# A change to a kernel

A Trainium2 kernel in raw Bass. Each change is traced through the code before it is run; then its result is given, and at the end why.

## The inputs

From the reference program:

~~~python
kernel_name = 'mk_adj_resnorm_d1_adj_64_a9d521'
_drawn_inputs = setup_inputs
def setup_inputs(seed: int = 0):
    np.random.seed(seed)
    _w = jnp.asarray
    def _rec_inputs():
        import jax
        import jax.numpy as jnp
        _gk = jax.random.key(seed)
        x = -9.806e-05 + 1 * jax.random.normal(jax.random.fold_in(_gk, 1), (8192, 64), jnp.float32)
        _a = jax.random.bernoulli(jax.random.fold_in(_gk, 2), 0.000976562, (8192, 8192))
        adj = _a.astype(jnp.int32)
        return x, adj
    x, adj = _rec_inputs()
    def _L0_gnn_setup():
        import jax, jax.numpy as jnp
        import numpy as np
        ALPHA = 0.2
        NEG_BIG = -9000000000000000.0
        key = jax.random.key(seed)
        k1, k2, k3, k4, k5 = jax.random.split(key, 5)
        N, M, F_in, F_out = (8192, 8192, 64, 64)
        item_embs = jax.random.normal(k1, (N, F_in), dtype=jnp.float32)
        entity_embs = jax.random.normal(k2, (M, F_in), dtype=jnp.float32)
        adj = jax.random.randint(k3, (N, M), 0, 2, dtype=jnp.int32)
        W = jax.random.normal(k4, (F_in, F_out), dtype=jnp.float32)
        a = jax.random.normal(k5, (2 * F_out, 1), dtype=jnp.float32)
        return {'item_embs': item_embs, 'entity_embs': entity_embs, 'adj': adj, 'W': W, 'a': a}
    _L0_gnn_all = _L0_gnn_setup()
    _L0_gnn_in = {k: v for k, v in _L0_gnn_all.items() if k in ('entity_embs', 'W', 'a', )}
    del _L0_gnn_all
    return {
        "x": x,
        "adj": adj,
        "L0_gnn_entity_embs": _L0_gnn_in["entity_embs"],
        "L0_gnn_W": _L0_gnn_in["W"],
        "L0_gnn_a": _L0_gnn_in["a"],
    }
def setup_inputs(seed=0):
    import zlib
    import numpy as np
    out = dict(_drawn_inputs(seed))
    spreads = {}
    factors = {}
    for name, (base, spread) in spreads.items():
        noise = np.random.default_rng([zlib.crc32(name.encode()), seed]).standard_normal(out[name].shape)
        drawn = base * np.exp(spread * noise) if base else spread * noise
        out[name] = jnp.asarray(drawn.astype(out[name].dtype))
    for name, factor in factors.items():
        out[name] = (out[name] * factor).astype(out[name].dtype)
    return out
~~~

## The kernel

This version passes the check below. Parts that the changes do not touch are left out, as marked.

~~~python
import concourse.bass as bass
from concourse import mybir
from contextlib import ExitStack
def gat_resnorm_kernel(
    nc: bass.Bass,
    x: bass.AP,
    adj: bass.AP,
    ent: bass.AP,
    w: bass.AP,
    a: bass.AP,
    out: bass.AP,
):
# ... lines 13 to 16 left out
    AX = mybir.AxisListType
    P = 128
    N, F = x.shape
    M = ent.shape[0]
    SB = 1024
    HB = SB // 2
    NB = SB // P
    HN = NB // 2
    NS = N // SB
    H = 2
    NU = NS * H
    NT = M // P
    UT = NT // H
    QC = 2048
    NC = M // QC
    UC = NC // H
    CT = QC // P
    HC = QC // 2
    SLOTS = 3
    G = 32
    ALPHA = 0.2
    LIFT = 2.0 ** 40
    UNIT = 2.0 ** -43
    NEAR = 2.0 ** -40
    EPS = 1e-5
# ... lines 42 to 47 stand in the diff
    ent_tiles = ent.rearrange("(t p) f -> p t f", p=P)
    ctx = ExitStack()
    with ctx:
        def sb(name, shape, dt):
            return ctx.enter_context(nc.sbuf_tensor(name, shape, dt))
        def pb(name, shape, dt):
            return ctx.enter_context(nc.psum_tensor(name, shape, dt))
        def sem(name):
            return ctx.enter_context(nc.semaphore(name))
        marks = [sb(f"marks{i}", [P, NB, QC], bf16) for i in range(SLOTS)]
        v_bcast = sb("v_bcast", [P, M], bf16)
        ent_sb = sb("ent_sb", [P, NT, F], fp32)
        probs = sb("probs", [P, RING, SB], fp32)
        w8_bcast = sb("w8_bcast", [P, 2, SB], fp32)
        w8_col = sb("w8_col", [P, N // P], fp32)
        w8_rows = sb("w8_rows", [N // P, P], fp32)
        shift_diag = sb("shift_diag", [P, 2, NB, P], bf16)
        hsum = sb("hsum", [P, HB], fp32)
        den_sb = sb("den_sb", [P, HB], fp32)
        x_now = sb("x_now", [P, NB, F], fp32)
        y_a = sb("y_a", [P, NB, F], fp32)
        y_b = sb("y_b", [P, NB, F], fp32)
        y_c = sb("y_c", [P, NB, F], fp32)
        h_first = sb("h_first", [P, NB, F], fp32)
        den_both = sb("den_both", [P, H, NB], fp32)
        weight = sb("weight", [P, H, NB], fp32)
        wd = sb("wd", [P, H, NB], fp32)
        wr = sb("wr", [P, H, NB, 1], fp32)
        e_low = sb("e_low", [P, 1, NB], fp32)
        e_diff = sb("e_diff", [P, H, NB], fp32)
        ident_f = sb("ident_f", [P, P], fp32)
        ident_b = sb("ident_b", [P, P], bf16)
        per_g = sb("per_g", [P, H], fp32)
# ... lines 81 to 93 stand in the diff
        g_a = sb("g_a", [P, NB], fp32)
        g_b = sb("g_b", [P, NB], fp32)
        e_a = sb("e_a", [P, NB, 1], fp32)
# ... lines 97 to 103 stand in the diff
        x_all = probs[:, RING // 2:RING, :].rearrange("p a n -> p (a n)").rearrange("p (n f) -> p n f", f=F)
        prod = marks[2][:, 0:HN, :].rearrange("p b m -> p (b m)").bitcast(fp32).rearrange("p (n f) -> p n f", f=F)
        early = marks[2][:, HN:NB, :].rearrange("p b m -> p (b m)").bitcast(fp32)
        w_in = early[0:F, 0:F]
        wT = early[0:F, 64:64 + F]
        a_in = early[0:F, 128:130]
        a_wide = early[0:F, 256:256 + 2 * P].rearrange("p (c n) -> p c n", c=2)
# ... lines 111 to 121 stand in the diff
        x_loaded = sem("x_loaded")
        ent_loaded = [sem(f"ent_loaded{c}") for c in range(NC)]
        v_step = sem("v_step")
        v_turned = sem("v_turned")
        v_rows_ready = sem("v_rows_ready")
        v_bcast_ps_ready = sem("v_bcast_ps_ready")
        v_bcast_ready = sem("v_bcast_ready")
        v_min_step = sem("v_min_step")
        v_min_ps_ready = sem("v_min_ps_ready")
        banks_flagged = sem("banks_flagged")
        act_cleaned = sem("act_cleaned")
        pool_const = sem("pool_const")
        pro_dve = sem("pro_dve")
        pro_pe = sem("pro_pe")
        cleaned = sem("cleaned")
        maxed = sem("maxed")
        w8_turned = sem("w8_turned")
        w8_rows_ready = sem("w8_rows_ready")
        w8_kept = sem("w8_kept")
# ... lines 141 to 147 stand in the diff
        copied = sem("copied")
        epi_ready = sem("epi_ready")
        first_read = sem("first_read")
        diff_step = sem("diff_step")
# ... lines 152 to 168 stand in the diff
        assert MAXES == UC * (HN * 2 + HN)
        def slot(g):
            return g % SLOTS
# ... lines 172 to 176 left out
        w8_kept_rows = nc.dram_tensor("w8_kept_rows", [N // P, P], fp32).ap()
        block = ctx.enter_context(nc.Block())
        @block.sync
        def _(sp):
# ... lines 181 to 186 left out
            sp.dma_start(x_all, x_rows).then_inc(x_all_loaded, 16)
            def load_w8(s):
                rows = w8_kept_rows[s * NB:(s + 1) * NB, :].rearrange("(o b) p -> o (b p)", o=1)
                sp.dma_start(w8_bcast[:, s % 2, :], rows.broadcast_to([P, SB])).then_inc(w8_ready[s % 2], 16)
            sp.wait_ge(w8_rows_ready, 2)
            sp.dma_start(w8_kept_rows, w8_rows[:, :]).then_inc(w8_kept, 16)
            sp.wait_ge(w8_kept, 16)
            for s in range(2):
# ... lines 195 to 206 stand in the diff
        def _(pool):
            def load_rows(g, pair):
                pool.dma_start(marks[slot(g)][:, 2 * pair:2 * pair + 2, :],
                               adj_rows[:, 2 * pair:2 * pair + 2, g * QC:(g + 1) * QC])\
                    .then_inc(adj_loaded[slot(g)][pair], 16)
            def load_columns(g, h, half):
                u, c = divmod(g, UC)
                s, side = divmod(u, H)
                at = (side * UC + c) * QC + h * HC
                rows = s * NB + half * HN
                pool.dma_start(marks[slot(g)][:, half * HN:(half + 1) * HN, h * HC:(h + 1) * HC],
                               adj_rows[:, rows:rows + HN, at:at + HC])\
                    .then_inc(adj_loaded[slot(g)][2 * h + half], 16)
            pool.memset(ident_f[:, :], 0.0).then_inc(pool_const, 1)
            pool.wait_ge(pool_const, 1)
            pool.affine_select(out=ident_f[:, :], in_=ident_f[:, :], compare_op=ALU.not_equal, fill=1.0,
                               base=0, pattern=[[-1, P]], channel_multiplier=1).then_inc(pool_const, 1)
            pool.memset(ones_f[:, :], 1.0).then_inc(pool_const, 1)
            pool.memset(mean_w, 1.0 / M).then_inc(pool_const, 1)
            pool.memset(minus_half[:, :, :], -0.5).then_inc(pool_const, 1)
            pool.memset(per_g[:, :], 0.0).then_inc(pool_const, 1)
            pool.wait_ge(pool_const, 6)
            for h in range(H):
# ... lines 230 to 238 stand in the diff
                    load_rows(g, pair)
# ... lines 240 to 319 stand in the diff
                g, b = divmod(q, NB)
                act.wait_ge(adj_loaded[slot(g)][b // 2], 16)
                piece = marks[slot(g)][:, b, :]
                nc.scalar.activation(piece, piece, ACT.Relu, scale=-1.0, bias=1.0).then_inc(act_cleaned, 1)
                act.wait_ge(act_cleaned, 2 * BY_ACT.index(q) + 1)
                nc.scalar.activation(piece, piece, ACT.Identity, bias=near_col[:, 0:1]).then_inc(act_cleaned, 1)
# ... lines 326 to 364 stand in the diff
                        if t == EXP_AT:
# ... lines 366 to 379 stand in the diff
        def _(dve):
# ... lines 381 to 387 stand in the diff
                ins = nc.vector.tensor_scalar(a_wide[:, c, :], ones_f[0:F, :], a_in[:, c:c + 1], None, ALU.mult)
            ins.then_inc(pro_dve, 1)
            dve.wait_ge(pro_pe, 1)
            nc.vector.tensor_copy(wT, misc_ps[0:F, 0:F]).then_inc(pro_dve, 1)
# ... lines 392 to 395 left out
            for c in range(NC + 1):
                tiles = slice(c * CT, (c + 1) * CT)
                if c < NC:
# ... lines 399 to 402 left out
                    nc.vector.tensor_reduce(v_col[:, tiles], prod[:, tiles, :], AX.X, ALU.add).then_inc(v_step, 1)
                if c:
                    dve.wait_ge(v_turned, c)
# ... lines 406 to 415 stand in the diff
                dve.wait_ge(x_all_loaded, 16)
                chained(nc.vector.tensor_tensor(x_prod, x_all, wa[:, 0, :, :].broadcast_to([P, N // P, F]), ALU.mult),
                        pro_dve, 5)
# ... lines 419 to 424 left out
            def clean(g, h, pair):
                dve.wait_ge(adj_loaded[slot(g)][2 * h + pair // 2], loads_of(g))
                piece = marks[slot(g)][:, 2 * pair:2 * pair + 2, h * HC:(h + 1) * HC]
                nc.vector.tensor_scalar(piece, piece, 0.0, NEAR, ALU.is_le, ALU.add).then_inc(cleaned, 1)
# ... lines 429 to 438 left out
            def row_max(q):
                if q in BY_ACT:
                    dve.wait_ge(act_cleaned, 2 * BY_ACT.index(q) + 2)
                else:
                    dve.wait_ge(cleaned, q + 1 - sum(k < q for k in BY_ACT))
# ... lines 444 to 456 stand in the diff
                n, w_now = u * NGUARD, w_col[:, s * NB:(s + 1) * NB]
                dve.wait_ge(maxed, PIECES if u == 0 else passes_before((u + 1) * UC))
                chained(nc.vector.tensor_reduce(g_a[:, :], vmax_part[:, u % 2, :, :], AX.X, ALU.max), guard_step, n + 1)
                chained(nc.vector.tensor_scalar(g_b[:, :], g_a[:, :], 1.0 / UNIT, NEAR / UNIT, ALU.mult, ALU.add),
                        guard_step, n + 2)
                chained(nc.vector.scalar_tensor_tensor(out=g_a[:, :], in0=g_b[:, :], scalar=v_min[:, 0:1],
                                                       in1=w_now, op0=ALU.max, op1=ALU.add), guard_step, n + 3)
                chained(nc.vector.scalar_tensor_tensor(out=g_b[:, :], in0=g_a[:, :], scalar=ALPHA, in1=g_a[:, :],
# ... lines 465 to 473 stand in the diff
                if s:
                    dve.wait_ge(weight_ready, s)
                chained(nc.vector.tensor_tensor(e_low[:, 0, :], both[:, 0, :], both[:, 1, :], ALU.min), diff_step, 2 * s + 1)
                nc.vector.tensor_tensor(e_diff[:, :, :], e_low[:, :, :].broadcast_to([P, H, NB]), both, ALU.subtract)\
# ... lines 478 to 510 stand in the diff
                chained(nc.vector.tensor_scalar(e_flag[:, :, :], e_a[:, :, :], 0.0, None, ALU.is_equal), epi_step, n + 4)
                chained(nc.vector.tensor_tensor(e_b[:, :, :], e_a[:, :, :], e_flag[:, :, :], ALU.add), epi_step, n + 5)
                chained(nc.vector.reciprocal(e_a[:, :, :], e_b[:, :, :]), epi_step, n + 6)
# ... lines 514 to 568 stand in the diff
            for n in range(PIECES):
                if n + 1 < PIECES and n + 1 not in BY_ACT:
                    clean_row(n + 1)
                if n % NB == 0:
                    dve.wait_ge(v_bcast_ready, (n // NB + 1) * HN)
                row_max(n)
                if n == 0:
                    dve.wait_ge(w8_turned, 1)
# ... lines 577 to 604 stand in the diff
            for c in range(2):
                mm = nc.tensor.matmul(misc_ps[:, 128 + c * F:128 + (c + 1) * F], a_wide[:, c, :], wT,
                                      start=True, stop=True)
            mm.then_inc(pro_pe, 1)
# ... lines 609 to 621 left out
            pe.wait_ge(w8_rows_ready, 1)
            pe.wait_ge(v_min_step, 2)
# ... lines 624 to 662 stand in the diff
            def counted(u, pair):
# ... lines 664 to 700 stand in the diff
def kernel(**inputs):
    import numpy as _np
# ... lines 703 to 711 left out
    shape = tuple(inputs["x"].shape)
# ... lines 713 to 716 left out
~~~

## The check

Each version is built for the chip and then run in the instruction-level simulator with its race detector on. The run must end, and the outputs must be finite and agree with the reference within bounds. A version can fail by a data race, a semaphore race, a deadlock, NaN or inf, wrong values, a read of memory that it has not written, or a refusal by the build. The simulator fills memory that was never written with NaN and refuses most reads of bytes that still belong to an earlier tile.

## Change 1, to the kernel above

~~~diff
--- before.py
+++ after.py
@@ -42,6 +42,24 @@
     RING = 8
     PV = UT + UT // 2
     LOW = -3.0e38
+    BY_DVE = 2, 13, 17, 21, 25, 29
+    TURN_AT = 5, 6, 7, 8
+    HOLD = 4
+    COPY_AT = 2
+    def by_act(t):
+        return t not in BY_DVE
+    ND = len(BY_DVE)
+    NA = UT - ND
+    def nth_of_act(u, t):
+        return u * NA + sum(by_act(k) for k in range(t))
+    def act_tile(n):
+        u, k = divmod(n, NA)
+        return u * UT + [t for t in range(UT) if by_act(t)][k]
+    def pieces_by(step):
+        last = UT + HOLD - 2
+        loads = [UT / (UT + 1) if m in TURN_AT else 2.0 for m in range(HOLD, last)]
+        done = sum(loads[0:max(0, step - HOLD)]) / sum(loads)
+        return int(PV * done + 0.5) if step < last else PV
     x_rows = x.rearrange("(p n) f -> p n f", p=P)
     out_rows = out.rearrange("(p n) f -> p n f", p=P)
     adj_rows = adj.rearrange("(p n) m -> p n m", p=P)
@@ -81,13 +99,15 @@
         ones_f = sb("ones_f", [P, P], fp32)
         v_col = sb("v_col", [P, NT], fp32)
         v8_col = sb("v8_col", [P, NT], fp32)
+        nv8_col = sb("nv8_col", [P, NT], fp32)
+        vk_col = sb("vk_col", [P, NT], fp32)
         v2k_col = sb("v2k_col", [P, NT], fp32)
         v_min = sb("v_min", [P, 1], fp32)
         v_min_p = sb("v_min_p", [P, 1], fp32)
         k_col = sb("k_col", [P, 1], fp32)
         w_col = sb("w_col", [P, N // P], fp32)
         mean_ent = sb("mean_ent", [P, 1, F], fp32)
-        e_round = sb("e_round", [P, NB], bf16)
+        e_round = sb("e_round", [P, NB, 1], bf16)
         e_keep = sb("e_keep", [P, 2 * H, NB, 1], fp32)
         vmax_part = sb("vmax_part", [P, 2, NB, 2 * UC], fp32)
         junk = sb("junk", [P, 2, QC], bf16)
@@ -97,7 +117,6 @@
         e_b = sb("e_b", [P, NB, 1], fp32)
         e_flag = sb("e_flag", [P, NB, 1], fp32)
         e_rstd = sb("e_rstd", [P, NB, 1], fp32)
-        minus_one = sb("minus_one", [P, 1, 1], fp32)
         near_col = sb("near_col", [P, 1], fp32)
         minus_half = sb("minus_half", [P, NB, 1], fp32)
         x_prod = probs[:, 0:RING // 2, :].rearrange("p a n -> p (a n)").rearrange("p (n f) -> p n f", f=F)
@@ -111,11 +130,16 @@
         wa = early[:, 512:512 + 2 * F].rearrange("p (c o f) -> p c o f", c=2, o=1)
         v_rows = early[:, 768:768 + NC * P // 2].bitcast(bf16).rearrange("p (c n) -> p c n", c=NC)
         mean_w = early[:, 1280:1280 + P]
-        tile_ps = [pb(f"tile_ps{i}", [P, SB], fp32) for i in range(2)]
-        h_ps = [pb(f"h_ps{i}", [P, HB], fp32) for i in range(2)]
-        den_ps = [pb(f"den_ps{i}", [P, HB], fp32) for i in range(2)]
-        misc_ps = den_ps[1]
-        wide_ps = [tile_ps[0][:, 0:HB], tile_ps[0][:, HB:SB], tile_ps[1][:, 0:HB], tile_ps[1][:, HB:SB], h_ps[0][:, :]]
+        act_ps = [pb(f"act_ps{i}", [P, SB], fp32) for i in range(2)]
+        dve_ps = pb("dve_ps", [P, SB], fp32)
+        h_ps = pb("h_ps", [P, HB], fp32)
+        den_ps = pb("den_ps", [P, HB], fp32)
+        misc_ps = den_ps
+        turned_h = dve_ps[:, 0:HB].rearrange("p (b h f) -> p h b f", b=HN, h=2)
+        turned_den = dve_ps[:, HB:HB + NB].rearrange("p (b h) -> p h b", b=HN)
+        wide_ps = [act_ps[0][:, 0:HB], act_ps[0][:, HB:SB], act_ps[1][:, 0:HB], act_ps[1][:, HB:SB],
+                   dve_ps[:, 0:HB], dve_ps[:, HB:SB]]
+        NW = len(wide_ps)
         adj_loaded = [[sem(f"adj_loaded{i}{k}") for k in range(4)] for i in range(SLOTS)]
         const_loaded = sem("const_loaded")
         x_all_loaded = sem("x_all_loaded")
@@ -141,7 +165,9 @@
         w8_ready = [sem(f"w8_ready{i}") for i in range(2)]
         guard_step = sem("guard_step")
         shift_ready = sem("shift_ready")
-        written = sem("written")
+        act_written = sem("act_written")
+        dve_written = sem("dve_written")
+        cleared = sem("cleared")
         masked = sem("masked")
         exp_done = sem("exp_done")
         pv_done = sem("pv_done")
@@ -152,17 +178,13 @@
         weight_ready = sem("weight_ready")
         epi_step = sem("epi_step")
         elu_exp = sem("elu_exp")
-        pool_epi_step = sem("pool_epi_step")
+        rstd_ready = sem("rstd_ready")
         out_stored = sem("out_stored")
         PRO_DVE = 6
         NGUARD = 7
-        NEPI, EPI_Y, EPI_MEAN = 12, 8, 10
-        NPOOL, POOL_H, POOL_SUM, POOL_SQUARE = 13, 5, 9, 11
-        TURN_AT = 7, 9, 11, 13
+        NEPI, EPI_W, EPI_Y, EPI_LOW, EPI_X, EPI_VAR = 23, 7, 8, 14, 16, 22
         WEIGHT_AT = 4
-        EXP_AT = 21
-        DIAG_AT = 30
-        H_AT, SUM_AT, CENTRE_AT, NORM_AT = 16, 24, 4, 18
+        EXP_AT = 20
         BY_ACT = 5, 7, 9, 11, 13, 15
         PIECES = UC * NB
         MAXES = 24
@@ -195,12 +217,12 @@
                 load_w8(s)
             for s in range(NS):
                 if s:
-                    sp.wait_ge(pool_epi_step, (s - 1) * NPOOL + POOL_SUM)
+                    sp.wait_ge(epi_step, (s - 1) * NEPI + EPI_X)
                 sp.dma_start(x_now[:, :, :], x_rows[:, s * NB:(s + 1) * NB, :]).then_inc(x_loaded, 16)
                 if 2 <= s + 1 < NS:
                     sp.wait_ge(exp_done, s * H * UT)
                     load_w8(s + 1)
-                sp.wait_ge(pool_epi_step, (s + 1) * NPOOL)
+                sp.wait_ge(epi_step, (s + 1) * NEPI)
                 sp.dma_start(out_rows[:, s * NB:(s + 1) * NB, :], y_b[:, :, :]).then_inc(out_stored, 16)
             sp.wait_ge(out_stored, 16 * NS)
         @block.gpsimd
@@ -230,9 +252,11 @@
                 pool.memset(per_g[h * F:(h + 1) * F, h:h + 1], 1.0 / G).then_inc(pool_const, 1)
                 pool.wait_ge(pool_const, 7 + h)
             pool.memset(v_rows, 0.0).then_inc(pool_const, 1)
-            pool.memset(minus_one[:, :, :], -1.0).then_inc(pool_const, 1)
             pool.memset(near_col[:, :], NEAR).then_inc(pool_const, 1)
             pool.memset(vmax_part[:, :, :, :], LOW).then_inc(pool_const, 1)
+            def root(s):
+                pool.wait_ge(epi_step, s * NEPI + EPI_VAR)
+                pool.tensor_tensor(e_rstd[:, :, :], e_a[:, :, :], minus_half[:, :, :], ALU.pow).then_inc(rstd_ready, 1)
             pool.wait_ge(ent_loaded[NC - 2], 16)
             for g in range(UC):
                 for pair in range(HN):
@@ -240,80 +264,19 @@
             pool.wait_ge(v_step, 2 * NC)
             for h in range(2):
                 load_columns(2, h, 0)
-            def chained(ins, count):
-                ins.then_inc(pool_epi_step, 1)
-                pool.wait_ge(pool_epi_step, count)
-            def diag_shift(u):
-                pool.wait_ge(guard_step, (u + 1) * NGUARD)
-                pool.tensor_tensor(shift_diag[:, u % 2, :, :],
-                                   ident_f[:, :].rearrange("p (o n) -> p o n", o=1).broadcast_to([P, NB, P]),
-                                   e_keep[:, u % (2 * H), :, :].broadcast_to([P, NB, P]), ALU.mult)\
-                    .then_inc(shift_ready, 1)
-            def rows_of(col):
-                return col.broadcast_to([P, NB, F])
-            def h_and_x(s):
-                n = s * NPOOL
-                pool.wait_ge(epi_step, s * NEPI + EPI_Y)
-                if s:
-                    pool.wait_ge(out_stored, s * 16)
-                chained(pool.tensor_tensor(h_first[:, :, :], h_first[:, :, :], rows_of(wr[:, 0, :, :]), ALU.mult), n + 1)
-                chained(pool.tensor_tensor(y_a[:, :, :], y_a[:, :, :], h_first[:, :, :], ALU.add), n + 2)
-                chained(pool.tensor_tensor(y_b[:, :, :], mean_ent[:, :, :].broadcast_to([P, NB, F]),
-                                           rows_of(e_flag[:, :, :]), ALU.mult), n + 3)
-                chained(pool.tensor_tensor(y_a[:, :, :], y_a[:, :, :], y_b[:, :, :], ALU.add), n + 4)
-                pool.wait_ge(x_loaded, 16 * (s + 1))
-                pool.tensor_tensor(y_a[:, :, :], y_a[:, :, :], x_now[:, :, :], ALU.add).then_inc(pool_epi_step, 1)
-            def elu_and_x(s):
-                n = s * NPOOL
-                pool.wait_ge(elu_exp, (s + 1) * 2)
-                chained(pool.tensor_tensor(y_a[:, :, :], y_a[:, :, :], y_b[:, :, :], ALU.add), n + 6)
-                chained(pool.tensor_tensor(y_a[:, :, :], y_a[:, :, :], y_c[:, :, :], ALU.add), n + 7)
-                chained(pool.tensor_tensor(y_a[:, :, :], y_a[:, :, :], minus_one[:, :, :].broadcast_to([P, NB, F]),
-                                           ALU.add), n + 8)
-                pool.tensor_tensor(y_a[:, :, :], y_a[:, :, :], x_now[:, :, :], ALU.add).then_inc(pool_epi_step, 1)
-            def centre(s):
-                n = s * NPOOL
-                pool.wait_ge(epi_step, s * NEPI + EPI_MEAN)
-                chained(pool.tensor_tensor(y_a[:, :, :], y_a[:, :, :], rows_of(e_b[:, :, :]), ALU.add), n + 10)
-                pool.tensor_tensor(y_b[:, :, :], y_a[:, :, :], y_a[:, :, :], ALU.mult).then_inc(pool_epi_step, 1)
-            def normalise(s):
-                n = s * NPOOL
-                pool.wait_ge(epi_step, (s + 1) * NEPI)
-                chained(pool.tensor_tensor(e_rstd[:, :, :], e_a[:, :, :], minus_half[:, :, :], ALU.pow), n + 12)
-                pool.tensor_tensor(y_b[:, :, :], y_a[:, :, :], rows_of(e_rstd[:, :, :]), ALU.mult)\
-                    .then_inc(pool_epi_step, 1)
-            def period(u):
-                s, side = divmod(u, H)
-                for t in range(UT):
-                    if s and side == 0:
-                        if t == H_AT:
-                            h_and_x(s - 1)
-                        if t == SUM_AT:
-                            elu_and_x(s - 1)
-                    if s and side == 1:
-                        if t == CENTRE_AT:
-                            centre(s - 1)
-                        if t == NORM_AT:
-                            normalise(s - 1)
-                    if t == DIAG_AT and u + 1 < NU:
-                        diag_shift(u + 1)
-                    if t % (CT // 2) == CT // 2 - 1:
-                        g, h = u * UC + t // CT + SLOTS, t % CT // (CT // 2)
-                        if g < NU * UC:
-                            pool.wait_ge(masked, u * UT + t + 1)
-                            for half in range(2):
-                                load_columns(g, h, half)
             pool.wait_ge(pro_pe, 3)
             pool.wait_ge(pro_dve, PRO_DVE + 1)
             for h in range(2):
                 load_columns(2, h, 1)
-            diag_shift(0)
-            for u in range(NU):
-                period(u)
-            h_and_x(NS - 1)
-            elu_and_x(NS - 1)
-            centre(NS - 1)
-            normalise(NS - 1)
+            for g in range(SLOTS, NU * UC):
+                for h in range(2):
+                    pool.wait_ge(masked, (g - SLOTS) * CT + (h + 1) * (CT // 2))
+                    for half in range(2):
+                        load_columns(g, h, half)
+                    if (g - SLOTS) // UC % H and g - SLOTS >= H * UC and (g - SLOTS) % UC == 0 and h:
+                        root((g - SLOTS) // UC // H - 1)
+            for s in range((NU * UC - SLOTS) // UC // H - 1, NS):
+                root(s)
         @block.scalar
         def _(act):
             def clean(q):
@@ -326,39 +289,47 @@
             def weights(s):
                 act.wait_ge(diff_step, (s + 1) * 2)
                 if s:
-                    act.wait_ge(epi_step, (s - 1) * NEPI + EPI_Y)
+                    act.wait_ge(epi_step, (s - 1) * NEPI + EPI_W)
                 nc.scalar.activation(weight[:, :, :], e_diff[:, :, :], ACT.Exp, scale=1.0 / LIFT)\
                     .then_inc(weight_ready, 1)
             def exp_of_h(s):
-                act.wait_ge(pool_epi_step, s * NPOOL + POOL_H)
-                nc.scalar.activation(y_b[:, :, :], y_a[:, :, :], ACT.Relu, scale=-1.0).then_inc(elu_exp, 1)
-                act.wait_ge(elu_exp, s * 2 + 1)
-                nc.scalar.activation(y_c[:, :, :], y_b[:, :, :], ACT.Exp, scale=-1.0).then_inc(elu_exp, 1)
-            def relu(u, t):
+                act.wait_ge(epi_step, s * NEPI + EPI_LOW)
+                nc.scalar.activation(y_c[:, :, :], y_b[:, :, :], ACT.Exp).then_inc(elu_exp, 1)
+            def copy_sums(u):
+                act.wait_ge(pv_done, (u + 1) * PV)
+                if u:
+                    act.wait_ge(epi_ready, u * HN)
+                nc.scalar.activation(den_sb[:, :], den_ps[:, :], ACT.Copy)
+                nc.scalar.activation(hsum[:, :], h_ps[:, :], ACT.Copy).then_inc(copied, 1)
+            def relu(n):
+                u, t = divmod(act_tile(n), UT)
                 s, side = divmod(u, H)
-                if t == 0 and side == 0:
+                if n % (H * NA) == 0:
                     act.wait_ge(w8_ready[s % 2], (s // 2 + 1) * 16)
-                if u or t >= 2:
-                    act.wait_ge(exp_done, u * UT + t - 1)
+                if n >= 2:
+                    act.wait_ge(exp_done, act_tile(n - 2) + 1)
                 j = side * UT + t
-                nc.scalar.activation(tile_ps[t % 2][:, :], w8_bcast[:, s % 2, :], ACT.Relu,
-                                     bias=v8_col[:, j:j + 1]).then_inc(written, 1)
+                nc.scalar.activation(act_ps[n % 2][:, :], w8_bcast[:, s % 2, :], ACT.Relu,
+                                     bias=v8_col[:, j:j + 1]).then_inc(act_written, 1)
             def exp(u, t):
                 act.wait_ge(masked, u * UT + t + 1)
                 if u or t >= RING:
                     before = u * UT + t - RING
                     act.wait_ge(pv_done, before // UT * PV + (before % UT // 2 + 1) * 3)
                 j = u % H * UT + t
-                nc.scalar.activation(probs[:, t % RING, :], tile_ps[t % 2][:, :], ACT.Exp, bias=v2k_col[:, j:j + 1])\
-                    .then_inc(exp_done, 1)
+                if by_act(t):
+                    nc.scalar.activation(probs[:, t % RING, :], act_ps[nth_of_act(u, t) % 2][:, :], ACT.Exp,
+                                         bias=v2k_col[:, j:j + 1]).then_inc(exp_done, 1)
+                else:
+                    nc.scalar.activation(probs[:, t % RING, :], dve_ps[:, :], ACT.Exp).then_inc(exp_done, 1)
             def period(u):
                 s, side = divmod(u, H)
                 for t in range(UT):
-                    if t + 1 < UT:
-                        relu(u, t + 1)
-                    elif u + 1 < NU:
-                        relu(u + 1, 0)
+                    if by_act(t) and nth_of_act(u, t) + 1 < NU * NA:
+                        relu(nth_of_act(u, t) + 1)
                     exp(u, t)
+                    if u and t == COPY_AT:
+                        copy_sums(u - 1)
                     if s and side == 0:
                         if t == WEIGHT_AT:
                             weights(s - 1)
@@ -366,14 +337,15 @@
                             exp_of_h(s - 1)
             for m in range(NT // HN):
                 act.wait_ge(v_bcast_ps_ready, m + 1)
-                nc.scalar.activation(v_bcast[:, m * HB:(m + 1) * HB], wide_ps[m % 5], ACT.Copy, scale=UNIT)\
+                nc.scalar.activation(v_bcast[:, m * HB:(m + 1) * HB], wide_ps[m % NW], ACT.Copy, scale=UNIT)\
                     .then_inc(v_bcast_ready, 1)
             for q in BY_ACT:
                 clean(q)
             act.wait_ge(banks_flagged, 1)
-            relu(0, 0)
+            relu(0)
             for u in range(NU):
                 period(u)
+            copy_sums(NU - 1)
             weights(NS - 1)
             exp_of_h(NS - 1)
         @block.vector
@@ -381,7 +353,7 @@
             def chained(ins, semaphore, count):
                 ins.then_inc(semaphore, 1)
                 dve.wait_ge(semaphore, count)
-            dve.wait_ge(pool_const, 12)
+            dve.wait_ge(pool_const, 11)
             nc.vector.tensor_copy(ident_b[:, :], ident_f[:, :]).then_inc(pro_dve, 1)
             dve.wait_ge(const_loaded, 48)
             for c in range(2):
@@ -406,10 +378,12 @@
                     nc.vector.tensor_copy(v_rows[0:CT, c - 1, :], misc_ps[0:CT, 0:P]).then_inc(v_rows_ready, 1)
             nc.vector.tensor_reduce(v_min_p[:, :], v_col[:, :], AX.X, ALU.min).then_inc(v_min_step, 1)
             nc.vector.tensor_scalar(v8_col[:, :], v_col[:, :], 1.0 - ALPHA, None, ALU.mult)
+            nc.vector.tensor_scalar(nv8_col[:, :], v_col[:, :], -(1.0 - ALPHA), None, ALU.mult)
             dve.wait_ge(v_min_ps_ready, 1)
             chained(nc.vector.tensor_reduce(v_min[:, :], misc_ps[:, 0:P], AX.X, ALU.min), v_min_step, 2)
             chained(nc.vector.tensor_scalar(k_col[:, :], v_min[:, :], -ALPHA, 2.0, ALU.mult, ALU.add),
                     v_min_step, 3)
+            nc.vector.tensor_scalar(vk_col[:, :], v_col[:, :], k_col[:, 0:1], None, ALU.add)
             nc.vector.tensor_scalar(v2k_col[:, :], v_col[:, :], ALPHA, k_col[:, 0:1], ALU.mult, ALU.add)\
                 .then_inc(v_min_step, 1)
             def w_of_items():
@@ -444,13 +418,13 @@
                 maximum(q // NB, q % NB, 0, QC, q)
             def passes_before(g):
                 return PIECES + (g - UC) * (MAXES // UC)
-            def maxes_of_half(g, h):
+            def maxes_of_half(g, h, rows):
                 dve.wait_ge(cleaned, cleaned_by(g, h, 1))
-                for b in range(HN):
+                for b in rows:
                     maximum(g, b, h * HC, HC, passes_before(g) + h * HN + b)
-            def maxes_of_rows(g):
+            def maxes_of_rows(g, rows):
                 dve.wait_ge(cleaned, cleaned_by(g, 1, 3))
-                for b in range(HN, NB):
+                for b in rows:
                     maximum(g, b, 0, QC, passes_before(g) + HN + b)
             def guard(u):
                 s = u // H
@@ -465,9 +439,12 @@
                                                        op0=ALU.mult, op1=ALU.max), guard_step, n + 4)
                 chained(nc.vector.scalar_tensor_tensor(out=g_a[:, :], in0=w_now, scalar=ALPHA, in1=g_b[:, :],
                                                        op0=ALU.mult, op1=ALU.subtract), guard_step, n + 5)
-                chained(nc.vector.tensor_scalar(e_round[:, :], g_a[:, :], k_col[:, 0:1], LIFT, ALU.subtract, ALU.mult),
+                chained(nc.vector.tensor_scalar(e_round[:, :, 0], g_a[:, :], k_col[:, 0:1], LIFT, ALU.subtract, ALU.mult),
                         guard_step, n + 6)
-                nc.vector.tensor_copy(e_keep[:, u % (2 * H), :, 0], e_round[:, :]).then_inc(guard_step, 1)
+                nc.vector.tensor_copy(e_keep[:, u % (2 * H), :, 0], e_round[:, :, 0]).then_inc(guard_step, 1)
+                nc.vector.tensor_tensor(shift_diag[:, u % 2, :, :],
+                                        ident_b[:, :].rearrange("p (o n) -> p o n", o=1).broadcast_to([P, NB, P]),
+                                        e_round[:, :, :].broadcast_to([P, NB, P]), ALU.mult).then_inc(shift_ready, 1)
             def differences(s):
                 both = e_keep[:, s % 2 * H:s % 2 * H + H, :, 0]
                 dve.wait_ge(guard_step, (s + 1) * H * NGUARD)
@@ -478,33 +455,38 @@
                     .then_inc(diff_step, 1)
             def rows_of(col):
                 return col.broadcast_to([P, NB, F])
-            def copy_sums(u):
-                dve.wait_ge(pv_done, (u + 1) * PV)
-                if u:
-                    dve.wait_ge(epi_ready, u * HN)
-                nc.vector.tensor_copy(den_sb[:, :], den_ps[u % 2][:, :])
-                nc.vector.tensor_copy(hsum[:, :], h_ps[u % 2][:, :]).then_inc(copied, 1)
-            def turned_h(u):
-                return h_ps[u % 2][:, :].rearrange("p (b h f) -> p h b f", b=HN, h=2)
-            def turned_den(u):
-                return den_ps[u % 2][:, 0:NB].rearrange("p (b h) -> p h b", b=HN)
             def halves(ap):
                 return ap.rearrange("p (h b) f -> p h b f", h=2)
+            def write(u, i):
+                s, side = divmod(u, H)
+                if u % H == 0 and i == 0:
+                    dve.wait_ge(w8_ready[s % 2], (s // 2 + 1) * 16)
+                if i:
+                    dve.wait_ge(exp_done, u * UT + BY_DVE[i - 1] + 1)
+                elif u:
+                    dve.wait_ge(exp_done, (u - 1) * UT + BY_DVE[-1] + 1)
+                if i == 1 and side:
+                    dve.wait_ge(first_read, s + 1)
+                elif i == 1 and s:
+                    dve.wait_ge(epi_step, (s - 1) * NEPI + EPI_Y)
+                j = side * UT + BY_DVE[i]
+                nc.vector.tensor_scalar(dve_ps[:, :], w8_bcast[:, s % 2, :], nv8_col[:, j:j + 1],
+                                        vk_col[:, j:j + 1], ALU.max, ALU.add).then_inc(dve_written, 1)
+            def clear_den(u):
+                if u + 1 < NU:
+                    dve.wait_ge(exp_done, (u + 1) * UT + BY_DVE[0] + 1)
+                else:
+                    dve.wait_ge(exp_done, u * UT + BY_DVE[-1] + 1)
+                nc.vector.memset(dve_ps[:, HB:HB + NB], 0.0).then_inc(cleared, 1)
             def read_first(s):
-                u = s * H
-                dve.wait_ge(epi_ready, (u + 1) * HN)
-                if s:
-                    dve.wait_ge(pool_epi_step, (s - 1) * NPOOL + 2)
-                nc.vector.tensor_copy(den_both[:, 0, :].rearrange("p (h b) -> p h b", h=2), turned_den(u))
-                nc.vector.tensor_copy(halves(h_first[:, :, :]), turned_h(u)).then_inc(first_read, 1)
+                dve.wait_ge(epi_ready, (s * H + 1) * HN)
+                nc.vector.tensor_copy(den_both[:, 0, :].rearrange("p (h b) -> p h b", h=2), turned_den)
+                nc.vector.tensor_copy(halves(h_first[:, :, :]), turned_h).then_inc(first_read, 1)
             def join(s):
-                u, n = s * H + 1, s * NEPI
-                dve.wait_ge(epi_ready, (u + 1) * HN)
-                dve.wait_ge(first_read, s + 1)
+                n = s * NEPI
+                dve.wait_ge(epi_ready, (s * H + 2) * HN)
                 dve.wait_ge(weight_ready, s + 1)
-                if s:
-                    dve.wait_ge(pool_epi_step, s * NPOOL)
-                chained(nc.vector.tensor_copy(den_both[:, 1, :].rearrange("p (h b) -> p h b", h=2), turned_den(u)),
+                chained(nc.vector.tensor_copy(den_both[:, 1, :].rearrange("p (h b) -> p h b", h=2), turned_den),
                         epi_step, n + 1)
                 chained(nc.vector.tensor_tensor(wd[:, :, :], den_both[:, :, :], weight[:, :, :], ALU.mult), epi_step, n + 2)
                 chained(nc.vector.tensor_tensor(e_a[:, :, 0], wd[:, 0, :], wd[:, 1, :], ALU.add), epi_step, n + 3)
@@ -514,55 +496,94 @@
                 chained(nc.vector.tensor_tensor(wr[:, :, :, 0], weight[:, :, :],
                                                 e_a[:, :, :].rearrange("p b o -> p o b").broadcast_to([P, H, NB]), ALU.mult),
                         epi_step, n + 7)
-                nc.vector.tensor_tensor(halves(y_a[:, :, :]), turned_h(u), halves(rows_of(wr[:, 1, :, :])), ALU.mult)\
+                nc.vector.tensor_tensor(halves(y_a[:, :, :]), turned_h, halves(rows_of(wr[:, 1, :, :])), ALU.mult)\
                     .then_inc(epi_step, 1)
-            def mean_of_y(s):
+            def add_first(s):
                 n = s * NEPI
-                dve.wait_ge(pool_epi_step, s * NPOOL + POOL_SUM)
-                chained(nc.vector.tensor_reduce(e_a[:, :, 0], y_a[:, :, :], AX.X, ALU.add), epi_step, n + 9)
-                nc.vector.tensor_scalar(e_b[:, :, :], e_a[:, :, :], -1.0 / F, None, ALU.mult).then_inc(epi_step, 1)
+                if s:
+                    dve.wait_ge(out_stored, s * 16)
+                chained(nc.vector.tensor_tensor(h_first[:, :, :], h_first[:, :, :], rows_of(wr[:, 0, :, :]), ALU.mult),
+                        epi_step, n + 9)
+                chained(nc.vector.tensor_tensor(y_a[:, :, :], y_a[:, :, :], h_first[:, :, :], ALU.add), epi_step, n + 10)
+                chained(nc.vector.tensor_tensor(y_b[:, :, :], mean_ent[:, :, :].broadcast_to([P, NB, F]),
+                                                rows_of(e_flag[:, :, :]), ALU.mult), epi_step, n + 11)
+                chained(nc.vector.tensor_tensor(y_a[:, :, :], y_a[:, :, :], y_b[:, :, :], ALU.add), epi_step, n + 12)
+                dve.wait_ge(x_loaded, 16 * (s + 1))
+                chained(nc.vector.tensor_tensor(y_a[:, :, :], y_a[:, :, :], x_now[:, :, :], ALU.add), epi_step, n + 13)
+                nc.vector.tensor_scalar(y_b[:, :, :], y_a[:, :, :], 0.0, None, ALU.min).then_inc(epi_step, 1)
+            def elu_and_mean(s):
+                n = s * NEPI
+                dve.wait_ge(elu_exp, s + 1)
+                chained(nc.vector.scalar_tensor_tensor(out=y_c[:, :, :], in0=y_a[:, :, :], scalar=0.0, in1=y_c[:, :, :],
+                                                       op0=ALU.max, op1=ALU.add), epi_step, n + 15)
+                chained(nc.vector.scalar_tensor_tensor(out=y_a[:, :, :], in0=y_c[:, :, :], scalar=-1.0, in1=x_now[:, :, :],
+                                                       op0=ALU.add, op1=ALU.add), epi_step, n + 16)
+                chained(nc.vector.tensor_reduce(e_a[:, :, 0], y_a[:, :, :], AX.X, ALU.add), epi_step, n + 17)
+                chained(nc.vector.tensor_scalar(e_b[:, :, :], e_a[:, :, :], -1.0 / F, None, ALU.mult), epi_step, n + 18)
+                nc.vector.tensor_tensor(y_a[:, :, :], y_a[:, :, :], rows_of(e_b[:, :, :]), ALU.add).then_inc(epi_step, 1)
             def variance(s):
                 n = s * NEPI
-                dve.wait_ge(pool_epi_step, s * NPOOL + POOL_SQUARE)
-                chained(nc.vector.tensor_reduce(e_b[:, :, 0], y_b[:, :, :], AX.X, ALU.add), epi_step, n + 11)
-                nc.vector.tensor_scalar(e_a[:, :, :], e_b[:, :, :], 1.0 / F, EPS, ALU.mult, ALU.add)\
-                    .then_inc(epi_step, 1)
+                dve.wait_ge(epi_step, n + 19)
+                chained(nc.vector.tensor_tensor(y_b[:, :, :], y_a[:, :, :], y_a[:, :, :], ALU.mult), epi_step, n + 20)
+                chained(nc.vector.tensor_reduce(e_b[:, :, 0], y_b[:, :, :], AX.X, ALU.add), epi_step, n + 21)
+                nc.vector.tensor_scalar(e_a[:, :, :], e_b[:, :, :], 1.0 / F, EPS, ALU.mult, ALU.add).then_inc(epi_step, 1)
+            def normalise(s):
+                dve.wait_ge(rstd_ready, s + 1)
+                nc.vector.tensor_tensor(y_b[:, :, :], y_a[:, :, :], rows_of(e_rstd[:, :, :]), ALU.mult).then_inc(epi_step, 1)
+            def clean_half(g, h, pairs):
+                for pair in pairs:
+                    clean(g, h, pair)
             def period(u):
                 s, side = divmod(u, H)
                 v = u + 1
                 a, b = v * UC, v * UC + 1
-                if v < NU:
-                    for pair in range(HN):
-                        clean(a, 0, pair)
-                    maxes_of_half(a, 0)
+                low, high = range(0, 2), range(2, HN)
+                third, fourth = range(HN, HN + 2), range(HN + 2, NB)
+                more = v < NU
+                if more:
+                    clean_half(a, 0, range(HN))
+                    maxes_of_half(a, 0, range(HN))
                 if u:
-                    copy_sums(u - 1)
+                    clear_den(u - 1)
                 if s and side == 1:
-                    mean_of_y(s - 1)
-                if v < NU:
-                    for pair in range(HN):
-                        clean(a, 1, pair)
-                    maxes_of_half(a, 1)
-                    maxes_of_rows(a)
-                if s and side == 1:
-                    variance(s - 1)
+                    elu_and_mean(s - 1)
+                if more:
+                    clean_half(a, 1, low)
+                    maxes_of_half(a, 1, range(HN))
+                    clean_half(a, 1, high)
+                    maxes_of_rows(a, third)
                 if u and side == 1:
                     read_first(s)
                 elif u:
                     join(s - 1)
-                if v < NU:
-                    for pair in range(HN):
-                        clean(b, 0, pair)
-                    maxes_of_half(b, 0)
-                    for pair in range(2):
-                        clean(b, 1, pair)
-                    maxes_of_half(b, 1)
-                    for pair in range(2, HN):
-                        clean(b, 1, pair)
-                    maxes_of_rows(b)
+                write(u, 1)
+                if s and side == 0:
+                    add_first(s - 1)
+                if s and side == 1:
+                    variance(s - 1)
+                if more:
+                    maxes_of_rows(a, fourth)
+                write(u, 2)
+                if more:
+                    clean_half(b, 0, range(HN))
+                    maxes_of_half(b, 0, range(HN))
+                if s and side == 1:
+                    normalise(s - 1)
+                write(u, 3)
+                if more:
+                    clean_half(b, 1, low)
+                    maxes_of_half(b, 1, range(HN))
+                write(u, 4)
+                if more:
+                    clean_half(b, 1, high)
+                    maxes_of_rows(b, third)
+                write(u, 5)
+                if more:
+                    maxes_of_rows(b, fourth)
                     guard(v)
                     if v % H:
                         differences(v // H)
+                    write(v, 0)
             w_of_items()
             nc.vector.tensor_scalar(w8_col[:, :], w_col[:, :], 1.0 - ALPHA, None, ALU.mult).then_inc(w8_rows_ready, 1)
             clean_row(0)
@@ -577,28 +598,32 @@
                     nc.vector.tensor_copy(w8_rows[:, :], misc_ps[0:N // P, 0:P]).then_inc(w8_rows_ready, 1)
                 if n == PIECES - 4:
                     dve.wait_ge(pro_pe, 3)
-                    chained(nc.vector.tensor_reduce(mean_ent[:, 0, :], h_ps[1][:, :].rearrange("p (t f) -> p f t", f=F),
+                    chained(nc.vector.tensor_reduce(mean_ent[:, 0, :], h_ps[:, :].rearrange("p (t f) -> p f t", f=F),
                                                     AX.X, ALU.add), pro_dve, PRO_DVE + 1)
             guard(0)
+            dve.wait_ge(banks_flagged, 1)
+            write(0, 0)
             for u in range(NU):
                 period(u)
-            copy_sums(NU - 1)
+            clear_den(NU - 1)
             join(NS - 1)
-            mean_of_y(NS - 1)
+            add_first(NS - 1)
+            elu_and_mean(NS - 1)
             variance(NS - 1)
+            normalise(NS - 1)
         @block.tensor
         def _(pe):
             def broadcast_v(c):
                 for t in range(CT):
                     m = (c * CT + t) // HN
-                    if t % HN == 0 and m >= 5:
-                        pe.wait_ge(v_bcast_ready, m - 5 + 1)
-                    mm = nc.tensor.matmul(wide_ps[m % 5][:, t % HN * P:(t % HN + 1) * P],
+                    if t % HN == 0 and m >= NW:
+                        pe.wait_ge(v_bcast_ready, m - NW + 1)
+                    mm = nc.tensor.matmul(wide_ps[m % NW][:, t % HN * P:(t % HN + 1) * P],
                                           ident_b[:, t:t + 1].broadcast_to([P, P]), v_rows[:, c, :],
                                           start=True, stop=True)
                     if t % HN == HN - 1:
                         mm.then_inc(v_bcast_ps_ready, 1)
-            pe.wait_ge(pool_const, 12)
+            pe.wait_ge(pool_const, 11)
             pe.wait_ge(const_loaded, 48)
             nc.tensor.matmul(misc_ps[0:F, 0:F], w_in, ident_f[0:F, 0:F], start=True, stop=True).then_inc(pro_pe, 1)
             pe.wait_ge(pro_dve, 3)
@@ -624,39 +649,41 @@
             nc.tensor.matmul(misc_ps[0:N // P, 0:P], w8_col[:, :], ident_f[:, :], start=True, stop=True)\
                 .then_inc(w8_turned, 1)
             for t in range(0, NT, HB // F):
-                mm = nc.tensor.matmul(h_ps[1][:, :], mean_w, ent_sb[:, t:t + HB // F, :], start=(t == 0),
+                mm = nc.tensor.matmul(h_ps[:, :], mean_w, ent_sb[:, t:t + HB // F, :], start=(t == 0),
                                       stop=(t + HB // F == NT))
             mm.then_inc(pro_pe, 1)
             pe.wait_ge(v_bcast_ready, NT // HN)
-            for bank in wide_ps[0:4]:
+            for bank in wide_ps:
                 mm = nc.tensor.matmul(bank, ident_b[:, :], ident_b[:, :].rearrange("p (o n) -> p o n", o=1)
                                       .broadcast_to([P, HN, P]), start=True, stop=True)
             mm.then_inc(banks_flagged, 1)
             def turn_marks(u, t):
-                pe.wait_ge(written, u * UT + t + 1)
+                if by_act(t):
+                    pe.wait_ge(act_written, nth_of_act(u, t) + 1)
+                    bank = act_ps[nth_of_act(u, t) % 2]
+                else:
+                    pe.wait_ge(dve_written, u * ND + BY_DVE.index(t) + 1)
+                    bank = dve_ps
                 if t == 0:
                     pe.wait_ge(shift_ready, u + 1)
                 g = u * UC + t // CT
                 for b in range(NB):
                     for k in range(P // G):
                         at = t % CT * P + k * G
-                        mm = nc.tensor.matmul(tile_ps[t % 2][k * G:(k + 1) * G, b * P:(b + 1) * P],
+                        mm = nc.tensor.matmul(bank[k * G:(k + 1) * G, b * P:(b + 1) * P],
                                               marks[slot(g)][:, b, at:at + G], shift_diag[:, u % 2, b, :],
                                               start=False, stop=True, skip_group_check=True)
                 mm.then_inc(masked, 1)
             def weighted(u, t):
                 pe.wait_ge(exp_done, u * UT + t + 1)
-                if t == 0 and u >= 2:
-                    if u % H:
-                        pe.wait_ge(epi_step, (u // H - 1) * NEPI + EPI_Y)
-                    else:
-                        pe.wait_ge(first_read, u // H)
-                if t == 0 and u == 1:
+                if t == 0:
                     pe.wait_ge(pro_dve, PRO_DVE + 1)
+                if t == 0 and u:
+                    pe.wait_ge(copied, u)
                 j = u % H * UT + t
                 for h in range(2):
                     for k in range(F // G):
-                        mm = nc.tensor.matmul(h_ps[u % 2][h * F + k * G:h * F + (k + 1) * G, :],
+                        mm = nc.tensor.matmul(h_ps[h * F + k * G:h * F + (k + 1) * G, :],
                                               ent_sb[:, j, k * G:(k + 1) * G], probs[:, t % RING, h * HB:(h + 1) * HB],
                                               start=(t == 0), stop=(t == UT - 1), skip_group_check=True)
                 mm.then_inc(pv_done, 1)
@@ -664,37 +691,40 @@
                 for h in range(2):
                     for i in range(2):
                         at = (2 * h + i) * G
-                        mm = nc.tensor.matmul(den_ps[u % 2][at:at + G, :], ones_f[:, 0:G],
+                        mm = nc.tensor.matmul(den_ps[at:at + G, :], ones_f[:, 0:G],
                                               probs[:, (2 * pair + i) % RING, h * HB:(h + 1) * HB],
                                               start=(pair == 0), stop=(pair == UT // 2 - 1), skip_group_check=True)
                 mm.then_inc(pv_done, 1)
-            def products(u, t):
-                weighted(u, t)
-                if t % 2:
-                    counted(u, t // 2)
+            def products(u, step):
+                for n in range(pieces_by(step), pieces_by(step + 1)):
+                    if n % 3 < 2:
+                        weighted(u, n // 3 * 2 + n % 3)
+                    else:
+                        counted(u, n // 3)
             def turn(u, b):
                 if b == 0:
                     pe.wait_ge(copied, u + 1)
-                nc.tensor.matmul(h_ps[u % 2][:, b * P:(b + 1) * P], hsum[:, b * P:(b + 1) * P], ident_f[:, :],
-                                 start=True, stop=True)
-                nc.tensor.matmul(den_ps[u % 2][:, b * 2:b * 2 + 2], den_sb[:, b * P:(b + 1) * P], per_g[:, :],
-                                 start=True, stop=True).then_inc(epi_ready, 1)
+                    pe.wait_ge(cleared, u + 1)
+                nc.tensor.matmul(dve_ps[:, b * P:(b + 1) * P], hsum[:, b * P:(b + 1) * P], ident_f[:, :],
+                                 start=(b == 0), stop=True, skip_group_check=True)
+                nc.tensor.matmul(dve_ps[:, HB + b * 2:HB + b * 2 + 2], den_sb[:, b * P:(b + 1) * P], per_g[:, :],
+                                 start=False, stop=True, skip_group_check=True).then_inc(epi_ready, 1)
             def period(u):
                 for t in range(UT):
                     if t + 1 < UT:
                         turn_marks(u, t + 1)
                     elif u + 1 < NU:
                         turn_marks(u + 1, 0)
-                    if t:
-                        products(u, t - 1)
-                    elif u:
-                        products(u - 1, UT - 1)
+                    if u:
+                        products(u - 1, UT + t)
+                    products(u, t)
                     if u and t in TURN_AT:
                         turn(u - 1, TURN_AT.index(t))
             turn_marks(0, 0)
             for u in range(NU):
                 period(u)
-            products(NU - 1, UT - 1)
+            for t in range(HOLD):
+                products(NU - 1, UT + t)
             for b in range(HN):
                 turn(NU - 1, b)
 _INS = ["x", "adj", "L0_gnn_entity_embs", "L0_gnn_W", "L0_gnn_a"]
~~~

### Trace

**Step 1. Hunks in order.**
- Constants: BY_DVE tiles, TURN_AT 5 to 8, HOLD 4, `pieces_by`.
- SBUF: `nv8_col`, `vk_col` added, `e_round` becomes 3-D, `minus_one` dropped.
- PSUM: `act_ps` 2x2 banks, `dve_ps` 2, `h_ps` 1, `den_ps` 1; `misc_ps = den_ps`; `wide_ps` has six banks.
- Semaphores: `written` splits into `act_written`/`dve_written`; `cleared` and `rstd_ready` are new; `pool_epi_step` goes. NEPI is 23.
- SP waits on `epi_step`. Pool keeps loads and `root`. ACT gets `copy_sums`. DVE gets `write`, `clear_den`, the whole epilogue and `shift_diag`. PE gets delayed products and turns into `dve_ps`.

**Step 2. Sizes and constants.** NT=64, UT=32, CT=16, UC=2, NU=16, NS=8, PV=48, ND=6, NA=26. PSUM is 4+2+1+1 = 8 banks, exactly full. SBUF grows by about 512 bytes; `marks` 98304, `probs` 32768, `v_bcast` and `ent_sb` 16384 each and the rest come to about 203000 of about 212,800. Pool constants: 1 memset, 2 select, 3 ones, 4 mean, 5 half, 6 per_g, 7–8, 9 v_rows, 10 near, 11 vmax. The waits for 11 match.

**Step 3. DVE tile values.** ACT forms relu(w8+v8), then exp adds 0.2v+k. DVE forms max(w8,-v8)+(v+k); with v8=0.8v that is relu(w8+v8)+0.2v+k. So the exp without bias is right. fp32 SBUF input, two fp32 pointer scalars and a 4-byte PSUM write are legal. `nv8_col` and `vk_col` are written before later incrementing DVE instructions whose counts DVE awaits, and `vk_col` reads `k_col` after `v_min_step` 3. Both are ready before `write(0, 0)`.

**Step 4. Written bits.** Does the masking matmul with `start=False` add onto DVE data? The flag loop covers all six `wide_ps` banks, and DVE and ACT wait `banks_flagged`. Then `turn` uses `start=(b == 0)` on bank 0 of `dve_ps`. The Trainium skill's PSUM page says such a matmul clears bits over the whole 2 KiB bank in the quadrants written. Columns 0–127 are set again; b=1,2,3 find clear bits and overwrite, setting 128–511. All bits are set afterwards. Bank 1 is never cleared, so the den columns accumulate; `nc.vector.memset(dve_ps[:, HB:HB + NB], 0.0)` gives zeros. Both banks end ready for masks.

**Step 5. Sharing `dve_ps` in one period.** Tile 2 is written by `write(u,0)` at the end of DVE period u-1, after exp of tile 29. `clear_den(u-1)` waits `exp_done` u*32+3, so tile 2 has been read. `turn(u-1,0)` at t=5 waits `cleared` u and `copied` u. Turns finish at t=8, when masks have reached tile 9. `write(u,1)` for tile 13 follows `read_first` or `join`, both behind all four `epi_ready` increments, and additionally waits `first_read` or EPI_Y. No bank overlap remains. `dve_written` count for (u,i) is 6u+i+1, which PE awaits. The last turn uses `clear_den(15)` behind exp of tile 29.

**Step 6. `pieces_by`.** last=34; the loads sum to 26*2+4*32/33 = 55.879. Values: step 4 gives 0, 5 gives 2, 9 gives 5, 11 gives 8, 13 gives 12, 32 gives 45, 33 gives 46, 34 gives 48. Each u issues pieces 0 to 47 once; u-1 ends at its step 33, which is t=1 of period u. The piece at step 4 is weighted(u,0), behind `copied` u. At step 20 the last is n=25, tile 17; at 31 tile 29. Products always trail the exps.

**Step 7. Ring deadlock?** exp(u,t) needs 3*((t-8)//2+1) pieces. t=8 needs 3 and step 8 gives 5; t=10 needs 6 against 8; t=12 needs 9 against 12; t=30 needs 36 against 43. Next period t=4 needs 45, t=6 needs 48, ready at t=1. The relu of the next ACT tile is issued before exp of the current one, and over a DVE tile it was issued one tile earlier (tile 3 at t=1). So `turn_marks(u,t+1)` can run while exp(u,t) waits. `copy_sums(u-1)` after exp(u,2) needs PE step t=1, whose mask is tile 2, already available. No cycle appears.

**Step 8. ACT banks.** relu(n) waits exp of `act_tile(n-2)`, the previous occupant of `act_ps[n % 2]`. For n=2 (tile 3) that is `exp_done` 1. `act_written` nth+1 agrees. `hsum` and `den_sb` are refilled only after `epi_ready` u*HN.

**Step 9. Epilogue counts and hazards.** join 1–8, add_first 9–14, elu 15–19, variance 20–22, normalise 23. Every RAW pair passes a wait: h_first by `first_read` in `write(u,1)`, y_a of n+8 by the wait on n+9, variance by n+19, e_a to Pool by EPI_VAR, back by `rstd_ready`. y_c is filled by ACT after EPI_LOW and read after `elu_exp`. y_b is rewritten at n+11 only after `out_stored`. `weight` is rewritten after EPI_W. The algebra max(y,0)+exp(min(y,0))-1+x is the old one.

**Step 10. SP and Pool order.** SP loads w8(s+1) after normalise(s-1), mid DVE period 2s+1; its first DVE use is `write(2s+2,0)` at that period's end. That closes. Pool roots: g-3 = 6,10,…,26 give s=0..5, then range(6,8). root(0) sits behind masked 112 (u=3, tile 16), needing DVE tiles 2 and 13 only; variance(0) precedes `write(3,2)`. Loads for slice 9 were issued before the root, so `clean_half(b, …)` is not blocked by it. In period u, b's second half needs 16 masked tiles, available after `write(u,1)`.

**Step 11. `shift_diag` reuse.** `guard(u+1)` overwrites the copy read by PE in period u-1. `write(u,5)` awaited exp of tile 25 of u, hence all masks of u-1. `e_round` is read behind `guard_step` n+6. The bf16 product with the identity is exact.

**Step 12. Prologue banks.** `den_ps` as `misc_ps` is last read at n=0; `h_ps` mean is read at PIECES-4. `weighted(0,0)` waits `pro_dve` 7, after both. The split of the row maxima keeps the order 0–3, 4–7, 8–11 of each slice; the bodies of `maximum` and `cleaned_by` are left out.

**Step 13. Weighing.** No fault was followed to a failure. The riskiest access is the turn into `dve_ps` between tiles 2 and 13, closed by `pe.wait_ge(cleared, u + 1)` on one side and the `first_read`/EPI_Y wait in `write` on the other. The forecast is that it passes; the remaining risk is a missed ordering in the dense schedule.

Verdict before the run: it passes the check (chance of passing: 84 in 100).

### Result

The version passed the check. It also gave the right result on a Trainium2 chip.

## Why change 1 passed

A near version failed with a data race:

~~~text
RaceCondition: Single-core race (core 0)
WRITE(junk) without proper synchronization with prior op WRITE(junk) which is DVE instruction #105, but this WRITE is only synchronized with DVE instructions through #104.
Prior Instruction I-3023 : DVE TENSOR_TENSOR_REDUCE_SUB_MAX wait:S[maxed]>=19 out=[dt.bfloat16@junk_set:[[4096, 128], [1, 2048]], dt.float32@vmax_part_set+32:[[64, 128], [1, 1]]] in=[dt.bfloat16@v_bcast_set+4096:[[8192, 128], [1, 2048]], dt.bfloat16@marks2_set:[[16384, 128], [1, 2048]], -300000000000000000000000000000000000000, 1] isa_opcode=174 verify=True op_name=TENSOR_TENSOR_REDUCE_SUB_MAX rd1_en=True subdim=0 shape=CustomDveShape.TTSS imm2=0.0 row=1 perf_max=0 stateful=False 
[cut]
~~~

From that version to this one (the hunks that bear on the fault; 10 others are left out):

~~~diff
--- before.py
+++ after.py
@@ -523,4 +539,5 @@
                 a, b = v * UC, v * UC + 1
                 low, high = range(0, 2), range(2, HN)
+                third, fourth = range(HN, HN + 2), range(HN + 2, NB)
                 more = v < NU
                 if more:
@@ -535,5 +552,5 @@
                     maxes_of_half(a, 1, range(HN))
                     clean_half(a, 1, high)
-                    maxes_of_rows(a, low)
+                    maxes_of_rows(a, third)
                 if u and side == 1:
                     read_first(s)
@@ -546,9 +563,11 @@
                     variance(s - 1)
                 if more:
-                    maxes_of_rows(a, high)
+                    maxes_of_rows(a, fourth)
                 write(u, 2)
                 if more:
                     clean_half(b, 0, range(HN))
                     maxes_of_half(b, 0, range(HN))
+                if s and side == 1:
+                    normalise(s - 1)
                 write(u, 3)
                 if more:
@@ -558,8 +577,8 @@
                 if more:
                     clean_half(b, 1, high)
-                    maxes_of_rows(b, low)
+                    maxes_of_rows(b, third)
                 write(u, 5)
                 if more:
-                    maxes_of_rows(b, high)
+                    maxes_of_rows(b, fourth)
                     guard(v)
                     if v % H:
~~~

The place that breaks most easily is the split of the row maxima. `maxes_of_rows(g, rows)` numbers each pass `passes_before(g) + HN + b`. That fits only rows 4 to 7: after the halves use +0 to +3 and +4 to +7, the rows must use +8 to +11. `third, fourth = range(HN, HN + 2), range(HN + 2, NB)` supplies those rows.

The near version passed `low` and `high`, rows 0 to 3. For g=2 `passes_before` gives 16, so row 0 was numbered 20 though eight passes of that slice stood before it, and 24 was due. I-3023 shows this: row 0 of `marks2_set`, all 2048 columns, `v_bcast_set+4096`, `wait:S[maxed]>=19`, one below its number. The rule, from the message, is that each write to `junk` must be synchronized with the prior write to the same bytes of it. With numbers four too low, a later pass was synchronized only through #104, not #105. The message does not name that pass; likely it is row 2, numbered 22. In this version the numbers 24 and 26 imply waits of 23 and 25, if `maximum`, left out, keeps the same offset.

The same slip would leave columns of rows 4 to 7 out of the guard's maximum (not run as a value error). The other edits between the two versions are not tested by that message.

The trace in hindsight. The forecast was right. Step 12 decided this point: "keeps the order 0–3, 4–7, 8–11" recounts correctly, since HN + b with b from 4 to 7 gives 8 to 11. It rested on the left-out body of `maximum`, as it said, and got one line while the ranking put `dve_ps` first.

Step 4 is false in "Bank 1 is never cleared": the `broadcast_v` and flag matmuls reach `dve_ps[:, HB:SB]` with `start=True`. Each flag matmul then writes all 512 columns, and no later matmul there has `start=True`, so the conclusion stands. Two small slips change nothing: step 6 names one piece at step 4, where `pieces_by` goes from 0 to 2 and so issues pieces 0 and 1, and in step 10 `masked` 112 is reached with tile 15 of u=3, the sixteenth.

The pass settles, for the simulator's run, the doubts over the delayed products, the ring and the Pool `root` waits. The separate chip run gave the right result.

To carry over. When a loop over rows is split and its pass number is computed from the row index, recount the first number of each part against the passes already issued, and check that the parts together still cover the original rows.
